# Layer-1 attention: schedule of the next chunk's head projections and query/key turns across the eight steps of a chunk

A Trainium2 kernel in raw Bass, reviewed for correctness before it was run.

## The reference

~~~python
import numpy as np
import jax
import jax.numpy as jnp
def _softmax(x, axis=-1):
    return jax.nn.softmax(x, axis=axis)
def _gelu(x):
    return jax.nn.gelu(x, approximate=True)
def _silu(x):
    return jax.nn.silu(x)
def _sigmoid(x):
    return jax.nn.sigmoid(x)
def _layernorm(x, axis=-1, eps=1e-05):
    m = jnp.mean(x, axis=axis, keepdims=True)
    v = jnp.var(x, axis=axis, keepdims=True)
    return (x - m) / jnp.sqrt(v + eps)
def _scatter_add(tgt, idx, src, axis=0):
    return tgt.at[idx].add(src)
def _segment_sum(src, seg, n):
    return jax.ops.segment_sum(src, seg, n)
kernel_name = 'mk_adaln_d2_jaxref_r4_3f2461'
def setup_inputs(seed: int=0):
    np.random.seed(seed)
    _w = jnp.asarray
    def _L0_attn_setup():
        import jax, jax.numpy as jnp
        import numpy as np
        PI = float(np.pi)
        EPS = 1e-06
        key = jax.random.key(seed)
        k1, k2, k3, k4, k5 = jax.random.split(key, 5)
        B, T, D, H, Dh = (4, 1024, 256, 16, 64)
        def xavier(k, shape):
            fan_in, fan_out = (shape[-2], shape[-1])
            lim = float(np.sqrt(6.0 / (fan_in + fan_out)))
            return jax.random.uniform(k, shape, jnp.float32, -lim, lim)
        return {'query': jax.random.normal(k1, (B, T, D), jnp.float32), 'W_Q': xavier(k2, (H, D, 1)), 'W_K': xavier(k3, (H, D, 1)), 'W_V': xavier(k4, (H, D, Dh)), 'W_O': xavier(k5, (D, Dh, H))}
    _L0_attn_in = _L0_attn_setup()
    def _L0_ffn_setup():
        import jax, jax.numpy as jnp
        import numpy as np
        B, S, D, F, E, K = (4, 512, 256, 1024, 4, 2)
        key = jax.random.key(seed)
        k = jax.random.split(key, 6)
        x = jax.random.normal(k[0], (B, S, D), jnp.float32)
        router_w = jax.random.normal(k[1], (D, E), jnp.float32) * D ** (-0.5)
        router_b = jnp.zeros((E,), jnp.float32)
        w1 = jax.random.normal(k[2], (E, D, F), jnp.float32) * 0.02
        w3 = jax.random.normal(k[3], (E, D, F), jnp.float32) * 0.02
        w2 = jax.random.normal(k[4], (E, F, D), jnp.float32) * 0.02
        return {'x': x, 'router_w': router_w, 'router_b': router_b, 'w1': w1, 'w3': w3, 'w2': w2}
    _L0_ffn_in = _L0_ffn_setup()
    _L0_c = _w((lambda *s: np.random.randn(*s).astype(np.float32) * 0.05)(8, 256))
    _L0_wmod = _w((lambda *s: np.random.randn(*s).astype(np.float32) * 0.05)(256, 6 * 256) * 256 ** (-0.5))
    def _L1_attn_setup():
        import jax, jax.numpy as jnp
        import numpy as np
        H = 16
        G = 4
        DIM = 256
        HD = DIM // H // G
        key = jax.random.key(seed)
        k1, k2, k3 = jax.random.split(key, 3)
        x = jax.random.normal(k1, (8, 1024, DIM), dtype=jnp.float32)
        w_qkvw = jax.random.normal(k2, (DIM, 4 * DIM), dtype=jnp.float32) * 0.02
        w_out = jax.random.normal(k3, (DIM, DIM), dtype=jnp.float32) * 0.02
        return {'x': x, 'w_qkvw': w_qkvw, 'w_out': w_out}
    _L1_attn_in = _L1_attn_setup()
    def _L1_ffn_setup():
        import jax, jax.numpy as jnp
        import numpy as np
        B, S, H, FFN, E = (2, 512, 256, 1024, 8)
        key = jax.random.key(seed)
        k0, k1, k2, k3 = jax.random.split(key, 4)
        return {'hidden_states': jax.random.normal(k0, (B, S, H), dtype=jnp.float32), 'Wr': jax.random.normal(k1, (H, E), dtype=jnp.float32) * 0.02, 'br': jnp.zeros((E,), dtype=jnp.float32), 'W1': jax.random.normal(k2, (E, H, FFN), dtype=jnp.float32) * 0.02, 'W2': jax.random.normal(k3, (E, FFN, H), dtype=jnp.float32) * 0.02}
    _L1_ffn_in = _L1_ffn_setup()
    _L1_c = _w((lambda *s: np.random.randn(*s).astype(np.float32) * 0.05)(8, 256))
    _L1_wmod = _w((lambda *s: np.random.randn(*s).astype(np.float32) * 0.05)(256, 6 * 256) * 256 ** (-0.5))
    _d = {'L0_attn_query': _L0_attn_in['query'], 'L0_attn_W_Q': _L0_attn_in['W_Q'], 'L0_attn_W_K': _L0_attn_in['W_K'], 'L0_attn_W_V': _L0_attn_in['W_V'], 'L0_attn_W_O': _L0_attn_in['W_O'], 'L0_ffn_router_w': _L0_ffn_in['router_w'], 'L0_ffn_router_b': _L0_ffn_in['router_b'], 'L0_ffn_w1': _L0_ffn_in['w1'], 'L0_ffn_w3': _L0_ffn_in['w3'], 'L0_ffn_w2': _L0_ffn_in['w2'], 'L0_c': _L0_c, 'L0_wmod': _L0_wmod, 'L1_attn_w_qkvw': _L1_attn_in['w_qkvw'], 'L1_attn_w_out': _L1_attn_in['w_out'], 'L1_ffn_Wr': _L1_ffn_in['Wr'], 'L1_ffn_br': _L1_ffn_in['br'], 'L1_ffn_W1': _L1_ffn_in['W1'], 'L1_ffn_W2': _L1_ffn_in['W2'], 'L1_c': _L1_c, 'L1_wmod': _L1_wmod}
    _x0 = _d['L0_attn_query']
    _d['L0_attn_query'] = jax.random.normal(jax.random.fold_in(jax.random.key(seed), 1), (8, 512, 256), dtype=_x0.dtype)
    del _x0
    return _d
def reference(L0_attn_query, L0_attn_W_Q, L0_attn_W_K, L0_attn_W_V, L0_attn_W_O, L0_ffn_router_w, L0_ffn_router_b, L0_ffn_w1, L0_ffn_w3, L0_ffn_w2, L0_c, L0_wmod, L1_attn_w_qkvw, L1_attn_w_out, L1_ffn_Wr, L1_ffn_br, L1_ffn_W1, L1_ffn_W2, L1_c, L1_wmod):
    def _L0_attn_ref(query, W_Q, W_K, W_V, W_O):
        import jax, jax.numpy as jnp
        import numpy as np
        PI = float(np.pi)
        EPS = 1e-06
        q = jnp.einsum('btd,hdo->btho', query, W_Q)
        k = jnp.einsum('btd,hdo->btho', query, W_K)
        V = jnp.einsum('btd,hde->bthe', query, W_V)
        q = jnp.tanh(q) * (PI / 4)
        k = jnp.tanh(k) * (PI / 4)
        cos_k, sin_k = (jnp.cos(k), jnp.sin(k))
        cos_q, sin_q = (jnp.cos(q), jnp.sin(q))
        cos_KV = jnp.cumsum(cos_k * V, axis=1)
        sin_KV = jnp.cumsum(sin_k * V, axis=1)
        heads = cos_q * cos_KV + sin_q * sin_KV
        cos_K = jnp.cumsum(cos_k, axis=1)
        sin_K = jnp.cumsum(sin_k, axis=1)
        denom = cos_q * cos_K + sin_q * sin_K + EPS
        heads = heads / denom
        return jnp.einsum('deh,bthe->btd', W_O, heads)
    def _L0_ffn_ref(x, router_w, router_b, w1, w3, w2):
        import jax, jax.numpy as jnp
        import numpy as np
        B, S, D, F, E, K = (4, 512, 256, 1024, 4, 2)
        b, s, d = x.shape
        T = b * s
        e = router_w.shape[1]
        xf = x.reshape(T, d)
        logits = xf @ router_w + router_b
        probs = jax.nn.softmax(logits, axis=-1)
        top_p, top_i = jax.lax.top_k(probs, K)
        top_p = top_p / jnp.sum(top_p, axis=-1, keepdims=True)
        gates = jnp.zeros((T, e), xf.dtype).at[jnp.arange(T)[:, None], top_i].add(top_p)
        h = jax.nn.silu(jnp.einsum('td,edf->etf', xf, w1)) * jnp.einsum('td,edf->etf', xf, w3)
        expert_out = jnp.einsum('etf,efd->etd', h, w2)
        out = jnp.einsum('te,etd->td', gates, expert_out)
        return out.reshape(b, s, d)
    def _L1_attn_ref(x, w_qkvw, w_out):
        import jax, jax.numpy as jnp
        import numpy as np
        H = 16
        G = 4
        DIM = 256
        HD = DIM // H // G
        B, S, dim = x.shape
        qkvw = x @ w_qkvw
        chunks = jnp.split(qkvw, G, axis=-1)
        subs = [jnp.split(t, G, axis=-1) for t in chunks]
        q = jnp.concatenate([subs[i][0] for i in range(4)], axis=0)
        k = jnp.concatenate([subs[i][1] for i in range(4)], axis=0)
        v = jnp.concatenate([subs[i][2] for i in range(4)], axis=0)
        w = jnp.concatenate([subs[i][3] for i in range(4)], axis=0)
        def shp(t):
            return t.reshape(B * G, H, -1, HD).swapaxes(1, 2)
        q, k, v = (shp(q), shp(k), shp(v))
        w = w.reshape(B * G, H, -1, HD)
        scale = HD ** (-0.5)
        scores = q @ k.swapaxes(-2, -1) * scale
        attn = jax.nn.softmax(scores, axis=-1)
        o = (attn @ v).swapaxes(1, 2).reshape(B, S, dim)
        return o * w.reshape(B, S, dim) @ w_out
    def _L1_ffn_ref(hidden_states, Wr, br, W1, W2):
        import jax, jax.numpy as jnp
        import numpy as np
        B, S, H, FFN, E = (2, 512, 256, 1024, 8)
        b, s, h = hidden_states.shape
        x = hidden_states.reshape(-1, h)
        route = jax.nn.sigmoid(x @ Wr + br)
        max_prob = jnp.max(route, axis=1, keepdims=True)
        max_ind = jnp.argmax(route, axis=1)
        out = jnp.zeros_like(x)
        n_experts = Wr.shape[1]
        for e in range(n_experts):
            mask = (max_ind == e)[:, None].astype(x.dtype)
            y = jax.nn.gelu(x @ W1[e], approximate=False) @ W2[e]
            out = out + mask * y
        out = out * max_prob
        return out.reshape(b, s, h)
    x = L0_attn_query
    mod = (_silu(L0_c) @ L0_wmod).reshape(L0_c.shape[0], 6, 1, -1)
    sa, ca, ga, sb, cb, gb = (mod[:, 0], mod[:, 1], mod[:, 2], mod[:, 3], mod[:, 4], mod[:, 5])
    ga = (2 * (ga >= 0) - 1) * jnp.maximum(jnp.abs(ga), 0.25)
    gb = (2 * (gb >= 0) - 1) * jnp.maximum(jnp.abs(gb), 0.25)
    h = _layernorm(x, axis=-1) * (1 + ca) + sa
    x = x + ga * _L0_attn_ref(h, L0_attn_W_Q, L0_attn_W_K, L0_attn_W_V, L0_attn_W_O)
    h = _layernorm(x, axis=-1) * (1 + cb) + sb
    x = x + gb * _L0_ffn_ref(h, L0_ffn_router_w, L0_ffn_router_b, L0_ffn_w1, L0_ffn_w3, L0_ffn_w2)
    mod = (_silu(L1_c) @ L1_wmod).reshape(L1_c.shape[0], 6, 1, -1)
    sa, ca, ga, sb, cb, gb = (mod[:, 0], mod[:, 1], mod[:, 2], mod[:, 3], mod[:, 4], mod[:, 5])
    ga = (2 * (ga >= 0) - 1) * jnp.maximum(jnp.abs(ga), 0.25)
    gb = (2 * (gb >= 0) - 1) * jnp.maximum(jnp.abs(gb), 0.25)
    h = _layernorm(x, axis=-1) * (1 + ca) + sa
    x = x + ga * _L1_attn_ref(h, L1_attn_w_qkvw, L1_attn_w_out)
    h = _layernorm(x, axis=-1) * (1 + cb) + sb
    x = x + gb * _L1_ffn_ref(h, L1_ffn_Wr, L1_ffn_br, L1_ffn_W1, L1_ffn_W2)
    return x
_drawn_inputs = setup_inputs
def setup_inputs(seed=0):
    import zlib
    import numpy as np
    out = dict(_drawn_inputs(seed))
    spreads = {'L0_ffn_router_b': (0.0, 0.8), 'L1_ffn_br': (0.0, 0.8)}
    factors = {'L0_ffn_router_w': 8.0,
     'L0_ffn_w1': 8.0,
     'L0_ffn_w3': 8.0,
     'L0_ffn_w2': 8.0,
     'L1_attn_w_qkvw': 8.0,
     'L1_attn_w_out': 8.0,
     'L1_ffn_Wr': 3.664,
     'L1_ffn_W1': 3.486,
     'L1_ffn_W2': 3.4,
     'L1_c': 3.372,
     'L1_wmod': 3.383}
    for name, (base, spread) in spreads.items():
        noise = np.random.default_rng([zlib.crc32(name.encode()), seed]).standard_normal(out[name].shape)
        drawn = base * np.exp(spread * noise) if base else spread * noise
        out[name] = jnp.asarray(drawn.astype(out[name].dtype))
    for name, factor in factors.items():
        out[name] = (out[name] * factor).astype(out[name].dtype)
    return out
~~~

## The kernel before

This version passed the check below.

Parts that the change does not touch are left out, as marked.

~~~python
import math
import concourse.bass as bass
from concourse import mybir
fp32 = mybir.dt.float32
i32 = mybir.dt.int32
f16 = mybir.dt.float16
ALU = mybir.AluOpType
ACT = mybir.ActivationFunctionType
AX = mybir.AxisListType
B, S, D = 8, 512, 256
T = B * S
NT = T // 128
PI = math.pi
BIGW = 39680
HALVES = ((0, 0), (0, 1), (1, 0))
FLAT = "p a b -> p (a b)"
KONST = 16
SIGNALS = """konst silu cT_ps cT modc_ps modc modr_ps modr modg gr_ps gr bn rs_v rs_a xn xT_ps v_a v_d hi lo qk_ps
w_hi w_lo th ck_hi ck_lo kc_ps dn V_ps kvf kv_hi kv_lo cum cum_b rd hd hdT_ps ht_hi ht_lo pr_ps yg cv_hi cv_lo
sc_ps hr hs_hi hs_lo hT_ps hT lg_ps rw_hi rw_lo rt rt_a rt_p rt_ps it a1_p mp_ps
tn_ps hTc up_ps su um uT_ps ut_hi ut_lo dn_ps y g_ps cb_a cb_s cb_m cb_x cb_y
aw_hi aw_lo n_xn n_xT n_v n_hi n_lo pj_ps qk rl_ps qt seld nmr pm pm_d s_ps sm mx_ps e_ps e_sb vm vm_p vr rcp fin
o_hi o_lo oT_ps oT gt_ps gs pd_ps wy wx wx_d""".split()
class Lane:
    def __init__(self, e):
        self.e, self.passed = e, {}
    def wait_ge(self, sem, n):
        if self.passed.get(sem, 0) < n:
            self.passed[sem] = n
            self.e.wait_ge(sem, n)
# ... lines 31 to 48 left out
def program(nc, x_in, wqk_in, wv_in, wo_in, rw_in, rb_in, w1_in, w3_in, w2_in, c0_in, m0_in,
# ... lines 50 to 52 left out
    with ctx:
        def sb(name, shape, dt=fp32):
            return ctx.enter_context(nc.sbuf_tensor(name, shape, dt))
        def dram(name, shape, dt=fp32):
            return nc.dram_tensor(name, shape, dt, kind="Internal").ap()
        s = {n: ctx.enter_context(nc.semaphore(n)) for n in SIGNALS}
        def slots(name, n):
            return [ctx.enter_context(nc.semaphore(f"{name}{i}")) for i in range(n)]
# ... lines 61 to 65 left out
        X = sb("X", [128, NT, D])
        BIG = sb("BIG", [128, BIGW])
# ... lines 68 to 75 left out
        MOD = sb("MOD", [8, 2, 6 * D])
# ... lines 77 to 84 left out
        ps = [ctx.enter_context(nc.psum_tensor(f"ps{i}", [128, 512], fp32)) for i in range(8)]
# ... lines 86 to 112 left out
        WM = area(2, 2, 6 * D)
        CS = area(2, D, parts=8)
        cT = area(2, 2, 8)
        GT = area(2, 2, D, parts=8)
# ... lines 117 to 120 left out
        QC, QS, TH = area(NT, 32), area(NT, 32), area(NT, 32)
        DN = TH[:, 0:16, :].rearrange("p a b -> p (a b)").rearrange("p (t n) -> p t n", n=16)
# ... lines 123 to 126 left out
        GB = area(8, D)
# ... lines 128 to 130 left out
        KVF = area.ring(2, 2, 1024)
        KVP = area.pairs(3, 2, 1024)
        cks = view(area.at, 2, 2, NT, 16, dt=f16)
        TM = area.ring(2, 2, 1024)
        HT = area.pairs(2, 8, 128)
# ... lines 136 to 142 left out
        ROWS = {3: (0, 0), 6: (0, 1), 8: (0, 2), 13: (1, 0), 15: (1, 1), 17: (1, 2)}
        row_no = {lj: i for i, lj in enumerate(ROWS.values())}
        A_TICKS = NT + 8
        def heads_of(ap):
            return ap.rearrange("p (h e) -> p h e", e=64)
        VR = [("v", 0, 0), ("v", 0, 1), ("v", 1, 0), ("v", 1, 1)]
# ... lines 149 to 153 left out
        WD = [dram("WD0", [128, 4 * 3 * 4096], f16), dram("WD1", [128, 8 * 2 * 4096], f16)]
        class Moe:
            def __init__(self, l, E, CH, w_rt, b_rt, gated):
# ... lines 157 to 162 left out
                NS = self.NS
# ... lines 164 to 206 left out
                self.YTv = self.YT[0:CH * T, :].rearrange("(c t p) d -> p c t d", c=CH, p=128)
                ins = ((w1_in, 2), (w3_in, 2), (w2_in, 8)) if l == 0 else ((v1_in, 2), (v2_in, 8))
                self.slabs = [(x, n, w[x].rearrange("(k p) n -> p k n", p=128), k, hf)
                              for x in range(E) for n, (w, k) in enumerate(ins) for hf in range(2)]
        M = [Moe(0, 4, 2, rw_in, rb_in, True), Moe(1, 8, 1, wr_in, br_in, False)]
        CV = [len(m.slabs) for m in M]
        per_layer = {n: 0 for n in SIGNALS}
        for n, total in dict(sc_ps=8, hr=2 * NT, hs_hi=NT, hs_lo=NT, hT_ps=NT, hT=NT, lg_ps=NT, rw_hi=1, rw_lo=1,
                             rt_a=1, rt_p=1, rt_ps=2, it=3, a1_p=4 * M[0].CH, mp_ps=4 * M[0].CH,
                             tn_ps=M[0].NS, hTc=M[0].NS, up_ps=4 * M[0].NS, su=2 * M[0].NS, um=2 * M[0].NS,
                             uT_ps=2 * M[0].NS, ut_hi=2 * M[0].NS, ut_lo=2 * M[0].NS, dn_ps=M[0].NS, y=M[0].NS,
                             g_ps=8, cb_a=NT, cb_m=NT, cb_x=NT, cv_hi=CV[0], cv_lo=CV[0]).items():
            per_layer[n] = total
        rt_at = {}
        def at(l, n):
            return per_layer[n] if l else 0
        slot_base = {}
        for l in range(2):
            NS = M[l].NS
            slot_base[l] = dict(
                hi=[0, 0, 0] if l == 0 else [16 * len(range(k, M[0].NS, 3)) for k in range(3)],
                y=[0, 0] if l == 0 else [16 * len(range(k, M[0].NS, 2)) for k in range(2)],
                yi=[0, 0, 0] if l == 0 else [32 * len(range(k, 8, 3)) for k in range(3)],
                hb=0 if l == 0 else 128, r=0 if l == 0 else 32, ew=0 if l == 0 else 512,
                cv=0 if l == 0 else 16 * (CV[0] // 2), sv=0 if l == 0 else 32 * (CV[0] // 2))
        area = Area(0)
        HFh, HFl = area.pair(2, 2048)
        KQ = area(16, 128)
        VT, WT = area.ring(3, 64, 16), area.ring(3, 16, 64)
        PB = area.ring(3, 4, 2, 256)
        Wq, Wu = area.pair(2, 1024), area.pair(2, 256)
        YG1 = [view(area.at + 256 * n, D) for n in range(2)]
        xnr, vr1 = area.ring(3, D), area.ring(3, 2, 128)
        SM = area.ring(4, 2, 16)
        negid, seld, nmr = area(128), area(32), area(16)
        awq = PB[0].rearrange('p b r f -> p (b r f)').rearrange('p (a b) -> p a b', a=2)
        awu = PB[1].rearrange('p b r f -> p (b r f)')[:, 0:512].rearrange('p (a b) -> p a b', a=2)
        assert area.at <= 4 * 3 * 2048
        PV = area.ring(2, 2, 16, 5, 16)
        OB = area.ring(2, 16, 16, 5)
        QT = area.ring(2, 4, 2, 16, 16)
        OF = [area(16, 64), view(35968, 16, 64)]
        assert area.at <= 35968
        area = Area(36992)
        xnr = [xnr, xnr + [view(area.at + 256 * n, D) for n in range(4)]]
        vr1 = [vr1, vr1 + [view(area.at + 256 * n, 2, 128) for n in range(4, 10)]]
        OI, OIP, OIT = area.ring(4, D), area.ring(2, 2, D, dt=f16), area.ring(2, 4, 128, dt=f16)
        GS = area.ring(2, D)
        EB = (5, 7)
        OW = dram("OW", [T * 4, 64])
        OWv = OW.rearrange("(t p r) f -> t p (r f)", p=128, r=4)
        N_DEPTH = (9, 8)
        N_STAGE = ({0: "first", 1: "second", 2: "third", 3: "fourth", 4: "fifth", 8: "project"},
                   {0: "first", 2: "second", 3: "third", 5: "fourth", 7: "fifth"})
        def n_bank(g):
            return 6 if g >= 16 else 6 + g % 2
        def norm_tile(bh, n):
            return 16 * bh + 4 * (n % 4) + n // 4
        def place1(h_, n):
            h0, b = 4 * (n // 4), n % 4
            return h_.rearrange("p k (h b t) -> p k h b t", h=16, b=4)[:, :, h0:h0 + 4, b, :]
        def heads_next(q):
            c, q2 = q // 8, q % 8
            if c == 7:
                return range(0)
            if c == 2:
                return range(6 * q2, min(6 * q2 + 6, 16)) if q2 < 3 else range(0)
            if c == 3:
                return {3: range(0, 4), 4: range(4, 10), 5: range(10, 16)}.get(q2, range(0))
            return range(3 * q2, min(3 * q2 + 3, 16)) if q2 < 6 else range(0)
        NQ = 64
        def pm_by(q):
            return ("d", "p") if q < 2 else ("p", "p")
        pm_p = [sum(pm_by(r).count("p") for r in range(q + 1)) for q in range(NQ)]
        pm_v = [sum(pm_by(r).count("d") for r in range(q + 1)) for q in range(NQ)]
        def vm_cut(q):
            return 8 if q < 61 else 0
        vm_n = [sum(2 if vm_cut(r) else 1 for r in range(q + 1)) for q in range(NQ)]
        N_FIRST, N_LAST, N_EACH = 19, 27, 3
        ov = out.rearrange("(t p) d -> p t d", p=128)
        def sync(e):
            sp = Lane(e)
            xv = x_in.rearrange("(t p) d -> p t d", p=128)
            def load_x(i):
                e.dma_start(X[:, 8 * i:8 * i + 8, :], xv[:, 8 * i:8 * i + 8, :]).then_inc(ld_x[i], 16)
            e.dma_start(CS[:, 0, :], c0_in).then_inc(ld_c, 16)
            e.dma_start(CS[:, 1, :], c1_in).then_inc(ld_c, 16)
            load_x(0)
            e.dma_start(WM[:, 0], m0_in.rearrange("(k p) n -> p k n", p=128)).then_inc(ld_m[0], 16)
            load_x(1)
            e.dma_start(shaped(wst[:, 0:64], (2, 32)), wqk_in.rearrange("(k p) n -> p k n", p=128)).then_inc(ld_w, 16)
            e.dma_start(shaped(wst[:, 64:2112], (2, 1024)), wv_in.rearrange("(k p) n -> p k n", p=128)).then_inc(ld_w, 16)
            e.dma_start(shaped(wst[:, 2112:4160], (8, 256)), wo_in.rearrange("(k p) n -> p k n", p=128)).then_inc(ld_w, 16)
            load_x(2)
            load_x(3)
            e.dma_start(WM[:, 1], m1_in.rearrange("(k p) n -> p k n", p=128)).then_inc(ld_m[1], 16)
            def convert_load(l, c):
                x, n, src, k, hf = M[l].slabs[c]
                st = M[0].st if l else cv_st
                if c >= 2:
                    sp.wait_ge(s["cv_lo"], at(l, "cv_lo") + c - 1)
                e.dma_start(shaped(st[c % 2], (k // 2, 2048 // k)),
                            src[:, hf * k // 2:(hf + 1) * k // 2, :]).then_inc(ld_cv[c % 2], 16)
            def convert_store(l, c):
                x, n, src, k, hf = M[l].slabs[c]
                pr = (cv_pr if l == 0 else M[0].hv)[c % 2]
                nslab = M[l].nslab
                sp.wait_ge(s["cv_lo"], at(l, "cv_lo") + c + 1)
                for m in range(2):
                    to = (x * 2 * nslab + m * nslab + n) * 2048 + hf * 1024
                    e.dma_start(WD[l][:, to:to + 1024], pr[m]).then_inc(st_cv[c % 2], 16)
            def convert(l, c):
                if c == 0:
                    convert_load(l, 0)
                if c + 1 < CV[l]:
                    convert_load(l, c + 1)
                convert_store(l, c)
            for i in range(NT):
                if 2 <= i < 2 + CV[0]:
                    convert(0, i - 2)
            def weights_in(l, i):
                if l and i >= 20:
                    i = i + 1 if i < 31 else 20
                n = M[l].E * M[l].span // 32
                for k in range(2):
                    sp.wait_ge(st_cv[k], slot_base[l]["sv"] + 32 * (CV[l] // 2))
                if l and i == 20:
                    sp.wait_ge(s["pd_ps"], NT)
                    sp.wait_ge(s["wx"], NT // 2)
                    sp.wait_ge(s["wx_d"], NT // 2)
                e.dma_start(BIG16[:, i * n:(i + 1) * n], WD[l][:, i * n:(i + 1) * n]).then_inc(ld_ew, 16)
            def router_in(l):
                m = M[l]
                e.dma_start(m.RWf, m.w_rt.rearrange("(k p) n -> p k n", p=128)).then_inc(ld_r, 16)
                e.dma_start(m.RB, m.b_rt.unsqueeze(0).broadcast_to([128, m.E])).then_inc(ld_r, 16)
            def rows_out(l, i):
                sp.wait_ge(s["hs_lo"], at(l, "hs_lo") + i + 1)
# ... lines 344 to 425 left out
        def tensor(e):
# ... lines 427 to 675 left out
                    m.then_inc(s["dn_ps"], 1)
                pe.wait_ge(s["rt"], rt_at[l, "yi"])
                pe.wait_ge(s["hr"], at(l, "hr") + 2 * NT)
                turn(0)
                reg(0)
                for j in range(NS):
                    if j + 1 < NS:
                        reg(j + 1)
                    up(j, 0)
                    if j:
                        turn_up(j - 1)
                    up(j, 1)
                    if j + 1 < NS:
                        turn(j + 1)
                    if j:
                        down(j - 1)
                turn_up(NS - 1)
                down(NS - 1)
            def gate_back(l, g):
                if g >= 3:
                    pe.wait_ge(s["cb_m"], at(l, "cb_m") + 4 * (g - 3) + 4)
                else:
                    pe.wait_ge(s["y"], at(l, "y") + M[l].NS)
                    pe.wait_ge(s["su"], at(l, "su") + 2 * M[l].NS)
                    if M[l].gated:
                        pe.wait_ge(s["um"], 2 * M[l].NS)
                gate(l, 1, ps[3 + g % 3], g).then_inc(s["g_ps"], 1)
            pe.wait_ge(s["yg"], 2 * NT)
            scale_rows(0, 0)
            for t in range(NT + 6):
                pre_tick(0, t)
            routing(0)
            experts(0)
            def norm_tick(bh, t):
                for k, n in steps(16, N_DEPTH[bh], t):
                    what = N_STAGE[bh].get(k)
                    g = 16 * bh + n
                    if what == "project":
                        project(0, n)
                    if what == "second":
                        pe.wait_ge(s["n_xn"], g + 1)
                        if bh:
                            pe.wait_ge(s["n_v"], 2 * g)
                        elif g >= 2:
                            pe.wait_ge(s["n_v"], 2 * g - 2)
                        for kk in range(2):
                            xn = xnr[bh][n % len(xnr[bh])]
                            m = e.transpose(ps[n_bank(g)][:, kk * 128:(kk + 1) * 128], xn[:, kk * 128:(kk + 1) * 128], ident[:, :])
                        m.then_inc(s["n_xT"], 1)
            def pj_free(n):
                if n >= 2:
                    c, h = (n - 2) // 20, (n - 2) % 20
                    if h < 16:
                        pe.wait_ge(s["qk"], 3 * (16 * c + h) + 3)
                    else:
                        pe.wait_ge(s["qt"], 4 * c + h - 15)
            def project(c, h):
                bh, ci = c // 4, c % 4
                n = 20 * c + h
                pj_free(n)
                pe.wait_ge(s["aw_lo"], 1)
                pe.wait_ge(s["n_lo"], 16 * bh + 4 * (h // 4) + 4)
                for k in range(2):
                    for p, (a, w) in enumerate(HALVES):
                        m = mm(ps[n % 2][:, 0:256], (HFh, HFl)[a][:, k, 128 * h:128 * h + 128], Wq[w][:, k, 256 * ci:256 * ci + 256],
                               k == 0 and p == 0, k == 1 and p == 2)
                m.then_inc(s["pj_ps"], 1)
            def turn_qk(c):
                pe.wait_ge(s["qk"], 48 * c + 48)
                src = KQ.rearrange("p h (s f d) -> p d s f h", s=2, d=4)
                for b in range(4):
                    n = 20 * c + 16 + b
                    pj_free(n)
                    for d in range(4):
                        m = mm(shaped(ps[n % 2][32 * d:32 * d + 32, :], (2, 16, 16)), ident[32 * b:32 * b + 32, 32 * b:32 * b + 32],
                               src[32 * b:32 * b + 32, d], True, True)
                    m.then_inc(s["rl_ps"], 1)
            def scores(q):
                if q >= NQ:
                    return
                if pm_by(q).count("d"):
                    pe.wait_ge(s["pm_d"], pm_v[q])
                pe.wait_ge(s["pm"], pm_p[q])
                if q >= 3:
                    pe.wait_ge(s["e_sb"], q - 2)
                else:
                    pe.wait_ge(s["cb_m"], NT)
                    pe.wait_ge(s["seld"], 4)
                for b in range(4):
                    m = mm(ps[2 + q % 3][32 * b:32 * b + 32, :], seld, PB[q % 3][:, b].rearrange("p r f -> p (r f)"), True, False)
                m.then_inc(s["s_ps"], 1)
            def less_max(q):
                if q >= NQ:
                    return
                pe.wait_ge(s["sm"], q + 1)
                mm(shaped(ps[2 + q % 3][:, :], (2, 16, 16)), negid, bc(SM[q % 4], 3, 16), False, True).then_inc(s["mx_ps"], 1)
            for g in range(3):
                gate_back(0, g)
            for i in range(NT + 1):
                if i % 4 == 3 and i // 4 + 3 < 8:
                    gate_back(0, i // 4 + 3)
                if 16 <= i:
                    norm_tick(0, i - 16)
            for t in range(17, 24):
                norm_tick(0, t)
            turn_qk(0)
            scores(0)
            scores(1)
            less_max(0)
            for q in range(NQ):
                less_max(q + 1)
                scores(q + 2)
                for h in heads_next(q):
                    project(q // 8 + 1, h)
                if N_FIRST <= q < N_LAST:
                    for n in range(N_EACH):
                        norm_tick(1, N_EACH * (q - N_FIRST) + n)
                if q % 8 == 5 and q < 56:
                    turn_qk(q // 8 + 1)
            def tail_tick(t):
                for k, i in steps(NT, 8, t):
                    if k == 5:
                        n = i + i // 4 + 1
                        if i % 4 == 0:
                            qb_free(n - 1)
                            gate(1, 0, ps[(1, 3)[(n - 1) % 2]], i // 4).then_inc(s["gt_ps"], 1)
                        qb_free(n)
                        pe.wait_ge(s["aw_lo"], 2)
                        pe.wait_ge(s["oT"], i + 1)
                        for kk in range(2):
                            for p, (a, w) in enumerate(HALVES):
                                m = mm(ps[(1, 3)[n % 2]][:, 0:256], OIT[i % 2][:, 2 * a + kk, :], Wu[w][:, kk, :],
                                       kk == 0 and p == 0, kk == 1 and p == 2)
                        m.then_inc(s["pd_ps"], 1)
                    if k == 3:
                        pe.wait_ge(s["o_lo"], i + 1)
                        if i:
                            pe.wait_ge(s["oT"], i)
                        else:
                            pe.wait_ge(s["e_sb"], NQ)
                        flat = OIP[i % 2].rearrange(FLAT)
                        for kk in range(4):
                            m = e.transpose(bank16(2)[:, kk, :], flat[:, kk * 128:(kk + 1) * 128], ident16[:, :])
                        m.then_inc(s["oT_ps"], 1)
            def qb_free(n):
                n -= 2
                if n < 0:
                    pe.wait_ge(s["e_sb"], NQ)
                    pe.wait_ge(s["qk"], 384)
                    pe.wait_ge(s["qt"], 32)
                elif n % 5 == 0:
                    pe.wait_ge(s["gs"], n // 5 + 1)
                else:
                    pe.wait_ge(s["wy"], n - n // 5)
            for t in range(6):
                tail_tick(t)
            pe.wait_ge(s["vr"], NQ)
            pe.wait_ge(s["fin"], 16)
            scale_rows(1, 0)
            for t in range(6, 12):
                tail_tick(t)
            for t in range(NT + 6):
                if 12 + t < NT + 7:
                    tail_tick(12 + t)
                pre_tick(1, t)
            routing(1)
            experts(1)
            for g in range(3):
                gate_back(1, g)
            for i in range(NT):
                if i % 4 == 3 and i // 4 + 3 < 8:
                    gate_back(1, i // 4 + 3)
        def vector(e):
            dve = Lane(e)
            def tt(o, a, b, op):
                return e.tensor_tensor(o, a, b, op)
            def stats(n, i):
                r = n % 4
                if n >= 4:
                    dve.wait_ge(s["bn"], 2 * (n - 4) + 2)
                e.bn_stats(bnst[:, r, :], X[:, i, :]).then_inc(s["bn"], 1)
                dve.wait_ge(s["bn"], 2 * n + 1)
                e.bn_aggr(stat[:, i, :], bnst[:, r, :]).then_inc(s["bn"], 1)
                if n % 4 == 3:
                    g = n // 4
                    dve.wait_ge(s["bn"], 2 * n + 2)
# ... lines 862 to 1017 left out
            def routing(l):
                m_ = M[l]
                E, CH, NS = m_.E, m_.CH, m_.NS
                LG, PR, MX, W3, GV, OH, SL = m_.LG, m_.PR, m_.MX, m_.W3, m_.GV, m_.OH, m_.SL
                c = Serial(dve, s["rt"], rt_at.get((0, "yi"), 0) if l else 0)
                dve.wait_ge(s["lg_ps"], at(l, "lg_ps") + NT)
                dve.wait_ge(ld_r, slot_base[l]["r"] + 32)
# ... lines 1025 to 1111 left out
                n = c.next()
                e.tensor_scalar(m_.ex, m_.ex, float(E - 1), float(m_.span), ALU.min, ALU.mult).then_inc(n, 1)
                n = c.next()
                e.tensor_copy(m_.ei, m_.ex).then_inc(n, 1)
# ... lines 1116 to 1160 left out
            def experts(l):
                m_ = M[l]
                NS = m_.NS
# ... lines 1164 to 1203 left out
            def norm_tick(t):
                for k, n in steps(16, N_DEPTH[0], t):
                    if N_STAGE[0].get(k) == "first":
                        i = norm_tile(0, n)
                        dve.wait_ge(s["rs_v"], 32 + 2 * (i // 4) + 2)
# ... lines 1209 to 1233 left out
            def sums(q):
                if q < 0:
                    return
                c, q2 = q // 8, q % 8
                dve.wait_ge(s["vm"], vm_n[q])
                dve.wait_ge(s["vm_p"], q + 1)
                dve.wait_ge(s["e_sb"], q + 1)
                if q2 == 0 and c >= 2:
                    dve.wait_ge(s["fin"], 2 * (c - 2) + 1)
                e.tensor_reduce(OB[c % 2][:, 2 * q2:2 * q2 + 2], PV[q % 2], AX.X, ALU.add).then_inc(s["vr"], 1)
                if q2 == 7:
                    dve.wait_ge(s["vr"], q + 1)
                    e.reciprocal(OB[c % 2][:, :, :, 4], OB[c % 2][:, :, :, 4]).then_inc(s["rcp"], 1)
# ... lines 1247 to 1301 left out
        def scalar(e):
# ... lines 1303 to 1413 left out
            def experts(l):
# ... lines 1415 to 1429 left out
                def up_hi(j):
                    R = len(m_.UPT)
# ... lines 1432 to 1441 left out
                    copy(m_.YO[j % 2], ps[4 + j % 2][:, 0:256]).then_inc(s["y"], 1)
                act.wait_ge(s["rt"], rt_at[l, "yi"])
                for k in range(4):
                    act.wait_ge(st_hb[k], slot_base[l]["hb"] + 128)
                turn(0)
                for j in range(NS):
                    up(j, 0)
                    if j:
                        up_hi(j - 1)
                    up(j, 1)
                    if j + 1 < NS:
                        turn(j + 1)
                    if j:
                        down(j - 1)
                    if l == 0 and j % 2 == 0 and j // 2 < CV[1]:
                        convert(1, j // 2)
                up_hi(NS - 1)
                down(NS - 1)
            def combine(l, i):
                m_ = M[l]
                g = i // 4
                act.wait_ge(ld_yi[g % 3], slot_base[l]["yi"][g % 3] + 16 * m_.CH * (g // 3 + 1))
                y = m_.YI[g % 3][:, 0, i % 4, :]
                e.activation(y, y, ACT.Copy, scale=m_.GV[0][:, i:i + 1]).then_inc(s["cb_a"], 1)
            for t in range(NT + 6):
                pre_tick(0, t)
            routing(0)
            experts(0)
            def norm_tick(bh, t):
                for k, n in steps(16, N_DEPTH[bh], t):
                    what = N_STAGE[bh].get(k)
                    g = 16 * bh + n
                    ring = vr1[bh]
                    v = ring[n % len(ring)]
                    if what == "project":
                        project(0, n)
                    if what == "first" and bh:
                        i = norm_tile(1, n)
                        act.wait_ge(s["nmr"], 1)
                        if n >= len(xnr[1]):
                            act.wait_ge(s["n_xT"], g + 1 - len(xnr[1]))
                        e.activation(xnr[1][n % len(xnr[1])], X[:, i, :], ACT.Identity, bias=nmr[:, i - 16:i - 15],
                                     scale=rstd[:, i:i + 1]).then_inc(s["n_xn"], 1)
                    if what == "fourth":
                        act.wait_ge(s["n_v"], 2 * g + 2)
                        if bh:
                            act.wait_ge(s["pj_ps"], 48 + 4 * (n // 4) + 4)
                        copy(place1(HFh, n), v.rearrange("p k (h t) -> p k h t", h=4)).then_inc(s["n_hi"], 1)
                    if what == "third":
                        b = norm_tile(bh, n) // 4
                        act.wait_ge(s["n_xT"], g + 1)
                        act.wait_ge(s["modc"], 4)
                        if n >= len(ring):
                            act.wait_ge(s["n_lo"], g + 1 - len(ring))
                        for kk in range(2):
                            e.activation(v[:, kk, :], ps[n_bank(g)][:, kk * 128:(kk + 1) * 128], ACT.Identity,
                                         bias=modT[:, 1, kk, b:b + 1], scale=modT[:, 1, 2 + kk, b:b + 1]).then_inc(s["n_v"], 1)
            def project(c, h):
                n = 20 * c + h
                act.wait_ge(s["pj_ps"], 16 * c + h + 1)
                if c:
                    act.wait_ge(s["rl_ps"], 4 * c)
                if c >= 3:
                    act.wait_ge(s["fin"], 2 * (c - 3) + 2)
                copy(KQ[:, h, :], ps[n % 2][:, 0:128]).then_inc(s["qk"], 1)
                copy(VT[c % 3][:, :, h], ps[n % 2][:, 128:192]).then_inc(s["qk"], 1)
                copy(WT[c % 3][:, h, :], ps[n % 2][:, 192:256]).then_inc(s["qk"], 1)
            def turn_qk(c):
                for b in range(4):
                    act.wait_ge(s["rl_ps"], 4 * c + b + 1)
                    if c >= 2:
                        act.wait_ge(s["pm"], pm_p[8 * (c - 2) + 7])
                    copy(QT[c % 2][:, b].rearrange("p s f h -> p (s f h)"), ps[(20 * c + 16 + b) % 2][:, :]).then_inc(s["qt"], 1)
            def powers(q):
                if q >= NQ:
                    return
                act.wait_ge(s["mx_ps"], q + 1)
                if q >= 2:
                    act.wait_ge(s["vm"], vm_n[q - 2])
                sc = ps[2 + q % 3][:, :]
                e.activation(ps[EB[q % 2]][:, :], sc, ACT.Exp, scale=0.5).then_inc(s["e_ps"], 1)
                if q >= 2:
                    act.wait_ge(s["vr"], q - 1)
                e.activation(PV[q % 2][:, :, :, 4, :], shaped(sc, (2, 16, 16)),
                             ACT.Exp, scale=0.5).then_inc(s["e_sb"], 1)
            act.wait_ge(ld_aw, 32)
            copy(Wq[0].rearrange(FLAT), awq.rearrange(FLAT)).then_inc(s["aw_hi"], 1)
            copy(Wu[0].rearrange(FLAT), awu.rearrange(FLAT)).then_inc(s["aw_hi"], 1)
            for i in range(NT + 1):
                if i < NT:
                    combine(0, i)
                if i and (i - 1) % 4 == 3:
                    root(16 + (i - 1) // 4, i - 1)
                if i >= 16:
                    norm_tick(0, i - 16)
            for t in range(17, 24):
                norm_tick(0, t)
            act.wait_ge(s["cb_x"], NT)
            act.wait_ge(s["cb_m"], NT)
            turn_qk(0)
            powers(0)
            for q in range(NQ):
                powers(q + 1)
                for h in heads_next(q):
                    project(q // 8 + 1, h)
                if N_FIRST <= q < N_LAST:
                    for n in range(N_EACH):
                        norm_tick(1, N_EACH * (q - N_FIRST) + n)
                if q % 8 == 5 and q < 56:
                    turn_qk(q // 8 + 1)
            def tail_tick(t):
                for k, i in steps(NT, 8, t):
                    if k == 7 and i % 4 == 3:
                        root(24 + i // 4, i)
                    if k == 5 and i % 4 == 0:
                        b = i // 4
                        act.wait_ge(s["gt_ps"], b + 1)
                        if b >= 2:
                            act.wait_ge(s["wy"], 4 * (b - 2) + 4)
                        copy(GS[b % 2], ps[(1, 3)[(i + b) % 2]][:, 0:256]).then_inc(s["gs"], 1)
                    if k == 4:
                        act.wait_ge(s["oT_ps"], i + 1)
                        if i >= 2:
                            act.wait_ge(s["pd_ps"], i - 1)
                        copy(OIT[i % 2], bank16(2)).then_inc(s["oT"], 1)
                    if k == 2:
                        act.wait_ge(ld_oi[i % 4], 16 * (i // 4 + 1))
                        if i >= 2:
                            act.wait_ge(s["oT_ps"], i - 1)
                        copy(OIP[i % 2][:, 0, :], OI[i % 4]).then_inc(s["o_hi"], 1)
            for t in range(12):
                tail_tick(t)
            act.wait_ge(s["fin"], 16)
            for t in range(NT + 6):
                if 12 + t < NT + 7:
                    tail_tick(12 + t)
                pre_tick(1, t)
            routing(1)
            experts(1)
            for i in range(NT):
                combine(1, i)
        def gpsimd(e):
            pool = Lane(e)
            k = s["konst"]
            def affine(ap, cmp, fill, base, pattern, cm):
                return e.affine_select(out=ap, in_=ap, compare_op=cmp, fill=fill, base=base, pattern=pattern, channel_multiplier=cm)
            def iota(ap, pattern, base=0, cm=0):
                return e.iota(ap, pattern, base=base, channel_multiplier=cm, allow_small_or_imprecise_dtypes=True)
            def tt(o, a, b, op):
                return e.tensor_tensor(o, a, b, op)
            e.memset(ident[:, :], 0.0).then_inc(k, 1)
            pool.wait_ge(k, 1)
            affine(ident[:, :], ALU.not_equal, 1.0, 0, [[-1, 128]], 1).then_inc(k, 1)
            e.memset(tri[:, :], 1.0).then_inc(k, 1)
            e.memset(stri[:, :], 1.0).then_inc(k, 1)
            e.memset(atri[:, :], 1.0).then_inc(k, 1)
            e.memset(ones[:, :], 1.0).then_inc(k, 1)
            e.memset(sel[:, :, :], 0.0).then_inc(k, 1)
            e.memset(half_pi[:, :], PI / 2).then_inc(k, 1)
            pool.wait_ge(k, 8)
            affine(tri[:, :], ALU.is_ge, 0.0, 0, [[1, 128]], -1).then_inc(k, 1)
            affine(stri[:, :], ALU.is_ge, 0.0, -1, [[1, 128]], -1).then_inc(k, 1)
            affine(atri[:, :], ALU.is_ge, 0.0, -1, [[-1, 128]], 1).then_inc(k, 1)
            affine(sel[:, :, :], ALU.not_equal, 1.0, 0, [[-1, 8], [0, 128]], 1).then_inc(k, 1)
            e.tensor_copy(ident16[:, :], ident[:, :]).then_inc(k, 1)
            iota(pcol[:, :], [[0, 1]], 0, 1).then_inc(k, 1)
            iota(iota_p[:, :], [[1, 128]]).then_inc(k, 1)
            iota(tile_no[:, :, :], [[NT, 2], [1, NT]], 1).then_inc(k, 1)
            for t in range(A_TICKS):
                for st, n in steps(NT, 9, t):
                    if st == 6:
                        pool.wait_ge(s["hi"], n + 1)
                        cut = slice(n * 128, (n + 1) * 128)
                        tt(hTl[:, :, cut], vr0[n % 5], hTh[:, :, cut], ALU.subtract).then_inc(s["lo"], 1)
            def spread_lo(i):
                for hf in range(2):
                    for j in range(2):
# ... lines 1619 to 1640 left out
            def routing(l):
                m_ = M[l]
                NS = m_.NS
# ... lines 1644 to 1653 left out
            def experts(l):
                m_ = M[l]
                NS = m_.NS
# ... lines 1657 to 1687 left out
            def norm_tick(bh, t):
                for st, n in steps(16, N_DEPTH[bh], t):
                    if N_STAGE[bh].get(st) == "fifth":
                        v = vr1[bh][n % len(vr1[bh])]
                        pool.wait_ge(s["n_hi"], 16 * bh + n + 1)
                        tt(place1(HFl, n), v.rearrange("p k (h t) -> p k h t", h=4), place1(HFh, n), ALU.subtract).then_inc(s["n_lo"], 1)
            def products(q):
                if q >= NQ:
                    return
                c, q2 = q // 8, q % 8
                qt = QT[c % 2]
                for r in range(2):
                    if pm_by(q)[r] == "p":
                        pool.wait_ge(s["qt"], 4 * c + 4)
                        if q >= 3:
                            pool.wait_ge(s["s_ps"], q - 2)
                        tt(PB[q % 3][:, :, r].rearrange("p b (f k) -> p b f k", k=16), bc(qt[:, :, 0, :, 2 * q2 + r], 3, 16),
                           qt[:, :, 1], ALU.mult).then_inc(s["pm"], 1)
            def values(q):
# ... lines 1707 to 1792 left out
def kernel(**inputs):
# ... lines 1794 to 1798 left out
    args = [nc.dram_tensor(k, v.shape, mybir.dt.from_np(v.dtype), kind="ExternalInput").ap() for k, v in arrays.items()]
    out = nc.dram_tensor("out_0", (T, D), fp32, kind="ExternalOutput").ap()
# ... lines 1801 to 1804 left out
~~~

## The change

While chunk c is processed over eight steps, the kernel projects the sixteen heads of chunk c+1 and transposes their queries and keys into `QT`. The change spreads this work more evenly. Heads go four per step over steps 0 to 3 (six per step in chunk 2), and the four turns are split into pairs on steps 4 and 5 instead of all falling on step 5. `turn_qk` takes the list of turns to issue, and a new `turns_next(q)` supplies it on both the tensor and scalar engines.

~~~diff
--- before.py
+++ after.py
@@ -270,11 +270,11 @@
             if c == 7:
                 return range(0)
             if c == 2:
                 return range(6 * q2, min(6 * q2 + 6, 16)) if q2 < 3 else range(0)
-            if c == 3:
-                return {3: range(0, 4), 4: range(4, 10), 5: range(10, 16)}.get(q2, range(0))
-            return range(3 * q2, min(3 * q2 + 3, 16)) if q2 < 6 else range(0)
+            return range(4 * q2, 4 * q2 + 4) if q2 < 4 else range(0)
+        def turns_next(q):
+            return {4: (0, 1), 5: (2, 3)}.get(q % 8, ()) if q < 56 else ()
         NQ = 64
         def pm_by(q):
             return ("d", "p") if q < 2 else ("p", "p")
         pm_p = [sum(pm_by(r).count("p") for r in range(q + 1)) for q in range(NQ)]
@@ -739,12 +739,12 @@
                     for p, (a, w) in enumerate(HALVES):
                         m = mm(ps[n % 2][:, 0:256], (HFh, HFl)[a][:, k, 128 * h:128 * h + 128], Wq[w][:, k, 256 * ci:256 * ci + 256],
                                k == 0 and p == 0, k == 1 and p == 2)
                 m.then_inc(s["pj_ps"], 1)
-            def turn_qk(c):
+            def turn_qk(c, bs):
                 pe.wait_ge(s["qk"], 48 * c + 48)
                 src = KQ.rearrange("p h (s f d) -> p d s f h", s=2, d=4)
-                for b in range(4):
+                for b in bs:
                     n = 20 * c + 16 + b
                     pj_free(n)
                     for d in range(4):
                         m = mm(shaped(ps[n % 2][32 * d:32 * d + 32, :], (2, 16, 16)), ident[32 * b:32 * b + 32, 32 * b:32 * b + 32],
@@ -777,9 +777,9 @@
                 if 16 <= i:
                     norm_tick(0, i - 16)
             for t in range(17, 24):
                 norm_tick(0, t)
-            turn_qk(0)
+            turn_qk(0, range(4))
             scores(0)
             scores(1)
             less_max(0)
             for q in range(NQ):
@@ -789,10 +789,9 @@
                     project(q // 8 + 1, h)
                 if N_FIRST <= q < N_LAST:
                     for n in range(N_EACH):
                         norm_tick(1, N_EACH * (q - N_FIRST) + n)
-                if q % 8 == 5 and q < 56:
-                    turn_qk(q // 8 + 1)
+                turn_qk(q // 8 + 1, turns_next(q))
             def tail_tick(t):
                 for k, i in steps(NT, 8, t):
                     if k == 5:
                         n = i + i // 4 + 1
@@ -1505,10 +1504,10 @@
                     act.wait_ge(s["fin"], 2 * (c - 3) + 2)
                 copy(KQ[:, h, :], ps[n % 2][:, 0:128]).then_inc(s["qk"], 1)
                 copy(VT[c % 3][:, :, h], ps[n % 2][:, 128:192]).then_inc(s["qk"], 1)
                 copy(WT[c % 3][:, h, :], ps[n % 2][:, 192:256]).then_inc(s["qk"], 1)
-            def turn_qk(c):
-                for b in range(4):
+            def turn_qk(c, bs):
+                for b in bs:
                     act.wait_ge(s["rl_ps"], 4 * c + b + 1)
                     if c >= 2:
                         act.wait_ge(s["pm"], pm_p[8 * (c - 2) + 7])
                     copy(QT[c % 2][:, b].rearrange("p s f h -> p (s f h)"), ps[(20 * c + 16 + b) % 2][:, :]).then_inc(s["qt"], 1)
@@ -1537,19 +1536,18 @@
             for t in range(17, 24):
                 norm_tick(0, t)
             act.wait_ge(s["cb_x"], NT)
             act.wait_ge(s["cb_m"], NT)
-            turn_qk(0)
+            turn_qk(0, range(4))
             powers(0)
             for q in range(NQ):
                 powers(q + 1)
                 for h in heads_next(q):
                     project(q // 8 + 1, h)
                 if N_FIRST <= q < N_LAST:
                     for n in range(N_EACH):
                         norm_tick(1, N_EACH * (q - N_FIRST) + n)
-                if q % 8 == 5 and q < 56:
-                    turn_qk(q // 8 + 1)
+                turn_qk(q // 8 + 1, turns_next(q))
             def tail_tick(t):
                 for k, i in steps(NT, 8, t):
                     if k == 7 and i % 4 == 3:
                         root(24 + i // 4, i)
~~~

## The check

The check is the build for the chip, then a run in the instruction-level simulator with its race detector on. The run must end, and the outputs must be finite and agree with the reference within bounds. The ways it can end:

A. it passes
B. a data race: two accesses to the same memory (SBUF, PSUM or DRAM) that nothing orders, a PSUM bank conflict among them
C. a semaphore race: a wait that different increments can meet, or an increment or clear that is not ordered with a wait and can change what the wait sees
D. deadlock or hang: instructions wait on each other for ever, whether the build finds the cycle, the simulator stops, or the run times out
E. NaN or inf turns up in an output or on the way
F. wrong values: finite, but they differ from the reference by more than the check allows
G. a read of memory that was never written or still holds another tile's data, or an access out of bounds
H. the build refuses the kernel: no space, an operand or instruction that the hardware rules do not allow, or a check of the builder such as low-precision accumulation
I. the chip stops the program with an error

## The review, before the run

**Waits of the turn on the tensor engine (highest risk).** The old call was guarded by `if q % 8 == 5 and q < 56:`. The new call, `turn_qk(q // 8 + 1, turns_next(q))`, runs on every q, and `turns_next` returns `()` on most of them.

In the tensor engine's `turn_qk(c, bs)`, the line `pe.wait_ge(s["qk"], 48 * c + 48)` stands before `for b in bs`. It is therefore emitted even when there is nothing to turn.

- Before the loop, chunk 0 is projected and turned, so `qk` has reached 16 × 3 = 48.
- At q = 0, `heads_next(0)` gives heads 0 to 3, so the tensor engine issues `project(1, 0..3)`. The scalar engine's three copies per head bring `qk` to 48 + 12 = 60.
- The tensor engine then reaches `turn_qk(1, ())` and waits for `qk >= 96`. `Lane.wait_ge` drops a wait only if an equal or larger value was already passed. The largest so far is 54, from `pj_free(23)`, so the wait is emitted.
- The missing 36 increments come from copies of heads 4 to 15. Each copy waits on `pj_ps`, whose matmuls sit later in the tensor engine's own stream, at q = 1 to 3.

The tensor engine therefore waits on work that only it can start. The scalar engine finishes q = 0 and stops in `powers(2)` on `mx_ps >= 3`, because `less_max(2)` is also behind the blocked wait. GpSimd and Vector starve behind them.

A second fault of the same kind lies at q >= 56. `turn_qk(8, ())` waits for `qk >= 432`, but the total is 8 × 48 = 384, as `pe.wait_ge(s["qk"], 384)` in `qb_free` confirms.

The scalar engine's `turn_qk` keeps all its waits inside the loop, so an empty `bs` costs it nothing there.

**The rest of the new schedule, with that wait set aside.**
- Heads before turns: all sixteen heads are issued by step 3 (step 2 in chunk 2), so turns at steps 4 and 5 come after them in program order on both engines.
- Turn counts: b = 0, 1 then 2, 3 is four per chunk. `rl_ps >= 4 * c + b + 1` and `qt` keep their totals.
- Banks `ps[n % 2]`: `n = 20 * c + 16 + b` is unchanged, and `pj_free` still waits for the evacuation two uses back.
- `KQ` is single-buffered, and the scalar engine's `rl_ps >= 4 * c` still protects it. The last turn stays at step 5, before the next chunk's projections.
- Chunk 4's heads now start at q = 24 rather than 27. Fifteen norm ticks (q = 19 to 23) have been issued by then, so `n_lo` can reach 16 + 8, and heads 0 to 3 need 20.
- At q = 25 the norm can have finished 11 tiles and 8 are needed. At q = 26 it is 14 against 12, and at q = 27 all 16.
- Rewriting `HFh` still waits for `pj_ps >= 48 + 4 * (n // 4) + 4`, which chunk 3's projections at q = 16 to 18 supply.
- `VT` and `WT` are rings of three, guarded by `fin >= 2 * (c - 3) + 2`. For chunk 4 that is `fin >= 4`, which concerns chunk 1, processed through q = 15.
- `QT[c % 2]` is guarded by `pm >= pm_p[8 * (c - 2) + 7]`, and those products are long past at step 4.

Shapes, dtypes and arithmetic are untouched. No race opens before the stall: the only difference reached is one more head at q = 0, and `pj_free(23)` orders its bank.

**Least trusted place:** the `qk` wait above `for b in bs` in the tensor engine's `turn_qk`, now reached at every q.

Chances: A 2%, B 1%, C 1%, D 94%, E 0.5%, F 0.5%, G 0.5%, H 0.4%, I 0.1%.

Forecast: D.

## The result

The version deadlocked.

~~~text
DeadlockException: Deadlock detected!
simulate(): machine quiescent with 6 timeline(s) still parked — deadlock:
  core 0 I-2714: parked on SemWait { wait: SyncWait { sync_type: semaphore, id: 190, ant_name: Some("s_ps"), wait_mode: sem_ge_imm, wait_value: Some(4), wait_reg: None }, receive_overhead_ns: 7 }
  core 0 I-2716: parked on DeviceAcquire { device: Engine { engine: DVE, component: WAIT_STAGE }, role: OTHER, parts: DeviceParts { mask: 65535, mode: 0 } }
  core 0 I-32264: parked on SemWait { wait: SyncWait { sync_type: semaphore, id: 183, ant_name: Some("qk"), wait_mode: sem_ge_imm, wait_value: Some(96), wait_reg: None }, receive_overhead_ns: 12 }
  core 0 I-4575: parked on SemWait { wait: SyncWait { sync_type: semaphore, id: 199, ant_name: Some("fin"), wait_mode: sem_ge_imm, wait_value: Some(2), wait_reg: None }, receive_overhead_ns: 0 }
  core 0 I-6024: parked on SemWait { wait: SyncWait { sync_type: semaphore, id: 194, ant_name: Some("e_sb"), wait_mode: sem_ge_imm, wait_value: Some(3), wait_reg: None }, receive_overhead_ns: 8 }
  core 0 I-9085: parked on SemWait { wait: SyncWait { sync_type: semaphore, id: 192, ant_name: Some("mx_ps"), wait_mode: sem_ge_imm, wait_value: Some(3), wait_reg: None }, receive_overhead_ns: 4 }
  Core 0: PE waits for ACT, ACT waits for PE.
  Core 0: PE is stuck at I-32264 (EventSemaphore, just before kernel.py:429): qk (Sem183) is 60 and must be >= 96. ACT I-9090 (Activation, kernel.py:1304) would add 1, but comes 3 instructions after I-9085, where ACT is stuck; 323 more instructions would add to it.
  Core 0: ACT is stuck at I-9085 (EventSemaphore, just before kernel.py:1521): mx_ps (Sem192) is 2 and must be >= 3. PE I-32265 (Matmult, kernel.py:429) would add 1, but comes 1 instruction after I-32264, where PE is stuck; 61 more instructions would add to it.
  Core 0: SP is stuck at I-4575 (DMACopy, kernel.py:389): fin (Sem199) is 0 and must be >= 2. PL I-6070 (TensorTensor, kernel.py:1589) would add 1, but comes 31 instructions after I-6024, where PL is stuck; 15 more instructions would add to it.
  Core 0: DVE is stuck at I-2714 (TensorReduce, kernel.py:1222): s_ps (Sem190) is 3 and must be >= 4. PE I-32271 (Matmult, kernel.py:429) would add 1, but comes 6 instructions after I-32264, where PE is stuck; 60 more instructions would add to it.
  Core 0: PL is stuck at I-6024 (EventSemaphore, just before kernel.py:1589): e_sb (Sem194) is 2 and must be >= 3. ACT I-9088 (Activation, kernel.py:1524) would add 1, but comes 2 instructions after I-9085, where ACT is stuck; 61 more instructions would add to it.
~~~

## The repair

A later version passed the same check. Against the failing version:

~~~diff
--- before.py
+++ after.py
@@ -735,22 +735,22 @@
                 pj_free(n)
                 pe.wait_ge(s["aw_lo"], 1)
                 pe.wait_ge(s["n_lo"], 16 * bh + 4 * (h // 4) + 4)
                 for k in range(2):
                     for p, (a, w) in enumerate(HALVES):
                         m = mm(ps[n % 2][:, 0:256], (HFh, HFl)[a][:, k, 128 * h:128 * h + 128], Wq[w][:, k, 256 * ci:256 * ci + 256],
                                k == 0 and p == 0, k == 1 and p == 2)
                 m.then_inc(s["pj_ps"], 1)
             def turn_qk(c, bs):
-                pe.wait_ge(s["qk"], 48 * c + 48)
                 src = KQ.rearrange("p h (s f d) -> p d s f h", s=2, d=4)
                 for b in bs:
                     n = 20 * c + 16 + b
+                    pe.wait_ge(s["qk"], 48 * c + 48)
                     pj_free(n)
                     for d in range(4):
                         m = mm(shaped(ps[n % 2][32 * d:32 * d + 32, :], (2, 16, 16)), ident[32 * b:32 * b + 32, 32 * b:32 * b + 32],
                                src[32 * b:32 * b + 32, d], True, True)
                     m.then_inc(s["rl_ps"], 1)
             def scores(q):
                 if q >= NQ:
                     return
                 if pm_by(q).count("d"):
~~~

## Which parts matter

Each of these was run through the same check:

- only the part of the repair at lines 744 to 744 (from `pe.wait_ge(s["qk"], 48 * c + 48)`) of the failing version: failed with a data race ("RaceCondition: Single-core race (core 0) / WRITE(BIG) without proper synchronization with prior op READ(BIG) which is PE instruction #6803, but this WRITE is only synchronized with PE instructions through #6802. / Prior Instruction I-32194 :  PE Matmult wait:S[qk]>=45 out=[dt.float32@ps0_set:[[512, 32], [1, 512]]] in=[dt.float32@BIG_set+4096:[[39680, 32], [4, 32], [128, 16]], dt.float32@ident_set:[[128, 32], [1, 32]]] start_tensor_calc=True stop_tensor_calc=True tile_size=(32, 32) tile_position=(0, 0) ")
- only the part of the repair at lines 748 to 748 (from `pj_free(n)`) of the failing version: deadlocked, as before

## Why

**The lines.** The tensor engine's `turn_qk(c, bs)` has `pe.wait_ge(s["qk"], 48 * c + 48)` before `for b in bs:`. In the loop over q, the old caller reached it only under `if q % 8 == 5 and q < 56:`. The new caller, `turn_qk(q // 8 + 1, turns_next(q))`, reaches it at every q. Where `turns_next` gives `()`, no matmul is issued, but the wait is, wherever `Lane` has not already passed its value.

**Order on the tensor engine.** At q = 0 it issues `less_max(1)`, `scores(2)` and `project(1, 0..3)`, and then `turn_qk(1, ())`, whose wait is `qk >= 96`. At q = 1 come `less_max(2)`, `scores(3)` and `project(1, 4..7)`. `Lane.wait_ge` does not drop the wait, because the largest `qk` value passed earlier is 54.

**Order on the scalar engine.** At q = 0 it issues `powers(1)` and the copies of heads 0 to 3. At q = 1 come `powers(2)`, whose first wait is `mx_ps >= 3`, and then the copies of heads 4 to 7.

**The cycle.** Chunk 0 gives 16 × 3 = 48 and heads 0 to 3 of chunk 1 give 12, so `qk` stops at 60, the tool's figure. The next increment lies behind the scalar engine's wait (I-9090 after I-9085). `mx_ps` is 2, from `less_max(0)` and `less_max(1)`. Its third increment is I-32265, one instruction behind the tensor engine's wait, I-32264. Each engine holds what the other waits for.

The rest follow. Vector sees `s_ps` at 3, GpSimd sees `e_sb` at 2, and the sync engine waits for `fin`, which GpSimd would raise.

**A second bad wait, never reached.** For q >= 56, `turn_qk(8, ())` asks for 432. The tool's counts give a total of 60 + 1 + 323 = 384, so no schedule could meet it. A run in which only this wait is bad: not run.

**The repair.** It moves the wait inside the loop, so a call with an empty list emits nothing. The part runs show that both halves are needed:
- Adding the wait inside and keeping the one above still deadlocks. The deletion is what removes the cycle.
- Deleting it without adding it back gives a data race. The printed matmul reads `BIG` at 4096, which is where `KQ` begins, over all sixteen heads, and writes `ps0`. Its wait is `qk>=45`, which is `pj_free(16)`: 3 × 14 + 3. That is the first turn of chunk 0, b = 0. `pj_free` orders the bank through head 14 only, while the turn also reads head 15. The wait for 48 supplies that ordering.

So the repair is a cure. It keeps the order between the head copies and the turn, and drops only the waits that had no turn behind them. For later b of a chunk `Lane` drops the repeat.

**Unrelated lines.** The new `heads_next`, `turns_next`, the two-and-two split and the scalar engine's `turn_qk` are left as they were by the repair, and that version passed. The scalar `turn_qk` has its waits inside its loop already.

**Not settled.** The race text names the writer only as WRITE(BIG). That it is the scalar copy of head 15 into `KQ` follows from the 45 against 48, but its instruction is not printed.

## On a chip

It would hang on a chip too: the two engines' own instruction streams hold each other, and by the code `qk` can never reach 96. The Trainium skill's page "Debugging Trainium Hangs" lists unsatisfiable semaphore waits as a usual cause of kernel hangs, and gives `NRT_TIMEOUT` or status 1204 as what the runtime reports. No chip run is shown.

## The review in hindsight

The review was right in letter and cause. The deciding step was to read what runs when `bs` is empty: "It is therefore emitted even when there is nothing to turn." It then counted `qk` to 60 against 96, checked that `Lane` would not drop the wait, and named the scalar engine's stop in `powers(2)` on `mx_ps >= 3`. The tool printed the same values.

Its second finding, 432 against a total of 384, agrees with the tool's remaining counts, although the run never got that far. Its clearance of the new head schedule and the split turns is borne out, because the repaired version keeps both and passed.

It did not say what the wait above the loop was for. `pj_free` covers the copies only through head 14 at b = 0, so simply dropping the wait would race. That was not needed for the forecast, but it is needed for the repair.

## What to carry to other kernels

When a guarded call becomes an unconditional call with a possibly empty list, read every statement outside the helper's loop: its waits still run on the empty trips. Work out the first such trip's wait value against the increments available by then, and the last trip's value against the total. Before moving or deleting such a wait, find out what it orders; here moving it into the loop, ahead of the turn, kept that order, and deletion alone ended in a data race.
